# A change to a kernel

A Trainium2 kernel in raw Bass. Each change is traced through the code before it is run; then its result is given, and at the end why.

## The inputs

From the reference program:

~~~python
kernel_name = 'mk_vit_tower_cls_d1_tok_img768_r4_f83ebf'
~~~

The reference program's inputs, by name, type and shape:

~~~text
x: float32 [16, 3, 128, 128]
cls_tok: float32 [1, 1, 192]
L0_tok_W: float32 [192, 768]
L0_tok_b: float32 [192]
L0_attn_qkv_w: float32 [192, 576]
L0_attn_qkv_b: float32 [576]
L0_attn_proj_w: float32 [192, 192]
L0_attn_proj_b: float32 [192]
L0_ffn_Wg: float32 [192, 8]
L0_ffn_bg: float32 [8]
L0_ffn_W1: float32 [8, 192, 768]
L0_ffn_b1: float32 [8, 768]
L0_ffn_W2: float32 [8, 768, 192]
L0_ffn_b2: float32 [8, 192]
~~~

## The kernel

This version passes the check below. Parts that the changes do not touch are left out, as marked.

~~~python
import concourse.bass as bass
from concourse import mybir
from contextlib import ExitStack
F32 = mybir.dt.float32
U32 = mybir.dt.uint32
I32 = mybir.dt.int32
BF16 = mybir.dt.bfloat16
ALU = mybir.AluOpType
ACT = mybir.ActivationFunctionType
AX = mybir.AxisListType
B = 16
C_IN, IMG, PATCH = 3, 128, 16
NPATCH = (IMG // PATCH) ** 2
N = NPATCH + 1
D = 192
DH_, DL_ = 128, D - 128
KT = PATCH * PATCH * C_IN // 128
H, DH = 12, 16
HH = H // 2
CH = HH * DH
VA = DH + 1
XW = N + VA
PAIRS = B // 2
ITERS = 6
E, HID = 8, 768
MT = HID // 128
TILES = PAIRS + 1
NTOK = B * N
ROWS = 128
TOPK = 2
SLOTS = 128
ST = (TOPK * NTOK + E * (SLOTS - 1)) // SLOTS
G = TOPK * TILES
# ... lines 34 to 36 left out
EPS = 1e-5
# ... lines 38 to 40 left out
class Area:
    def __init__(self, tensor):
        self.tensor, self.used = tensor, 0
    def take(self, n):
        self.used += n
        return self.tensor[:, self.used - n:self.used]
    def again(self):
        self.used = 0
def build(nc, xp, cls_tok, tok_w, tok_b, qkv_w, qk_b, v_b, proj_w, proj_b, wg, bg, w1, b1, w2, b2, out):
    ctx = ExitStack()
    with ctx:
        def sb(name, shape, dt=F32):
            return ctx.enter_context(nc.sbuf_tensor(name, shape, dt))
        def sem(name):
            return ctx.enter_context(nc.semaphore(name))
        tokw = sb("tokw", [128, KT, D])
        tokb = sb("tokb", [128, D])
# ... lines 58 to 65 left out
        wg_h = sb("wg_h", [DH_, E])
        wg_l = sb("wg_l", [DL_, E])
        bgb = sb("bgb", [128, E])
        ident = sb("ident", [128, 128])
        ones = sb("ones", [1, N])
        mask = sb("mask", [CH, HH])
        hid = sb("hid", [128, TILES, D])
# ... lines 73 to 80 stand in the diff
        xT_l = sb("xT_l", [DL_, 2, N])
        qT = [front.take(4 * N).rearrange("p (f m n) -> p f m n", f=2, m=2) for s in range(2)]
        kT = [front.take(4 * N)[0:CH].rearrange("p (f m n) -> p f m n", f=2, m=2) for s in range(2)]
        spare = sb("spare", [128, 4 * HH * N])
        kbd = [t.rearrange("p (f m h n) -> p f m h n", f=2, m=2, h=HH) for t in (front.take(4 * HH * N), spare[:, :])]
# ... lines 86 to 91 left out
        wall = sb("wall", [ROWS, B * H, VA])
        csum = sb("csum", [N, B * H])
        mx2 = sb("mx2", [N, 2])
        grow = sb("grow", [1, 4])
# ... lines 96 to 101 stand in the diff
        V = [spare[0:N, HH * N * c:HH * N * (c + 1)].rearrange("p (h n) -> p h n", n=N) for c in range(4)]
        Fin = [area.take(HH * N).rearrange("p (h n) -> p h n", n=N) for c in range(4)]
        den = sb("den", [N, 2, H])
        rden = sb("rden", [N, 2, H])
        ctxv = sb("ctxv", [N, 2, D])
        cT_h = sb("cT_h", [DH_, 2, NPATCH])
# ... lines 108 to 119 stand in the diff
        ysum = area.take(D)
        yout = [area.take(D) for p in range(2)]
# ... lines 122 to 129 stand in the diff
        topf = sb("topf", [128, TILES, TOPK])
        gk = sb("gk", [128, 4, TILES])
        chosen = sb("chosen", [128, TOPK, TILES, E])
# ... lines 133 to 167 left out
        token_of = sb("token_of", [128, 2, TOPK, TILES], BF16)
        npad_row = sb("npad_row", [128, 1])
        tri_e = sb("tri_e", [128, E, E])
        before = sb("before", [128, 128])
        before_b = sb("before_b", [128, 128], BF16)
        ones_b = sb("ones_b", [128, 128], BF16)
        w1h = big[:, 0:E * HID].rearrange("p (e n) -> p e n", e=E)
        w1l = big[0:DL_ + 1, E * HID:2 * E * HID].rearrange("p (e n) -> p e n", e=E)
        w2a = sb("w2a", [128, E, MT * D])
        x2_rows = nc.dram_tensor("x2_rows", (NTOK, D), F32).ap()
        sums = nc.dram_tensor("sums", (NTOK + SLOTS, D), F32).ap()
        sx = [ctx.enter_context(nc.psum_tensor(f"sx{m}", [128, 2, 512], F32)) for m in range(2)]
        bank = [ctx.enter_context(nc.psum_tensor(f"bank{b}", [128, 512], F32)) for b in range(4)]
        half_heads = [sx[m][0:N, :, 0:HH * N].rearrange("p b (h n) -> p b h n", n=N) for m in range(2)]
        gram = [sx[m][0:N, :, 0:HH * XW].rearrange("p b (h n) -> p b h n", n=XW) for m in range(2)]
        HP, HTP = sx
        XP, YP = bank[0], bank[1:3]
        P = [sx[c // 2][0:N, c % 2, 0:HH * N] for c in range(4)]
# ... lines 186 to 196 stand in the diff
            sem(n) for n in ("emb_done", "emb_free", "stat_ok", "mv_ok"))
        eps_ok, sqrt_ok, rstd_ok = (sem(n) for n in ("eps_ok", "sqrt_ok", "rstd_ok"))
        xncls_ok, clsT_done, clsT_ok, xn_ok, xnT_done, xT_ok = (
            sem(n) for n in ("xncls_ok", "clsT_done", "clsT_ok", "xn_ok", "xnT_done", "xT_ok"))
        qk_done, v_done, q_ok, k_ok, kbd_ok, vx_ok = (
            sem(n) for n in ("qk_done", "v_done", "q_ok", "k_ok", "kbd_ok", "vx_ok"))
# ... lines 203 to 209 left out
        t_ok, p1_done, qs_ok, sm_ok, v_ok, p2_done, fin_ok = (
            sems(n, 4) for n in ("t_ok", "p1_done", "qs_ok", "sm_ok", "v_ok", "p2_done", "fin_ok"))
        hb_ok, wv_done, den_ok, rden_ok, ctx_ok, ctxT_done, cT_ok, proj_done, h2_ok, stat2_ok, mv2_ok = (
            sem(n) for n in ("hb_ok", "wv_done", "den_ok", "rden_ok", "ctx_ok", "ctxT_done", "cT_ok", "proj_done",
                             "h2_ok", "stat2_ok", "mv2_ok"))
        eps2_ok, sqrt2_ok, rstd2_ok, x2_ok, x2T_done, x2T_ok = (
            sem(n) for n in ("eps2_ok", "sqrt2_ok", "rstd2_ok", "x2_ok", "x2T_done", "x2T_ok"))
        logit_done, logit_ok, top_ok, topi_ok, topf_ok, gdiff_ok, gexp_ok = (
            sem(n) for n in ("logit_done", "logit_ok", "top_ok", "topi_ok", "topf_ok", "gdiff_ok", "gexp_ok"))
        token_ok, inp_idx_ok, b2_in, ysum_ok, gsplit_ok, found_ok = (
            sem(n) for n in ("token_ok", "inp_idx_ok", "b2_in", "ysum_ok", "gsplit_ok", "found_ok"))
        chosen_ok, count_ok, total_done, rank_done = (
            sem(n) for n in ("chosen_ok", "count_ok", "total_done",
                             "rank_done"))
        sge_ok, in_j_ok, slot_p_ok, in_p_ok, val_ok = (
# ... lines 225 to 232 stand in the diff
            sem(n) for n in ("xe_done", "xe_ok", "l1_done", "h_ok", "hT_done", "hT_ok", "l2_done", "y_ok"))
        block = ctx.enter_context(nc.Block())
# ... lines 235 to 240 stand in the diff
            return [(dram[(2 * t + m) * N + 1:(2 * t + m + 1) * N, :], slice(m * NPATCH, (m + 1) * NPATCH))
                    for m in range(2)]
# ... lines 243 to 272 stand in the diff
        @block.gpsimd
        def _(pool):
            pool.memset(ident[:, :], 0.0).then_inc(ident_zero, 1)
            pool.memset(mask[:, :], 1.0).then_inc(mask_one, 1)
            pool.memset(tri_e[:, :, :], 1.0).then_inc(tri_ok, 1)
            pool.memset(before[:, :], 1.0).then_inc(before_ok, 1)
# ... lines 279 to 281 left out
            for m in range(2):
                pool.wait_ge(eidx_ok, 5 + m)
                pool.iota(i_img[m * NPATCH:(m + 1) * NPATCH, 0:PAIRS], pattern=[[2, PAIRS]], base=m,
                          channel_multiplier=0).then_inc(eidx_ok, 1)
            pool.wait_ge(eidx_ok, 7)
            pool.iota(i_img[:, PAIRS:TILES], pattern=[[0, 1]], base=0, channel_multiplier=1).then_inc(eidx_ok, 1)
            for m in range(2):
                pool.wait_ge(eidx_ok, 8 + m)
                pool.iota(i_tok[m * NPATCH:(m + 1) * NPATCH], pattern=[[0, 1]], base=1,
# ... lines 291 to 298 stand in the diff
            pool.wait_ge(mask_one, 1)
            pool.affine_select(out=mask[:, :], in_=mask[:, :], compare_op=ALU.is_ge, fill=0.0, base=0,
                               pattern=[[-DH, HH]], channel_multiplier=1).then_inc(mask_half, 1)
# ... lines 302 to 306 left out
                               pattern=[[1, E], [-1, E]], channel_multiplier=0).then_inc(tri_ok, 1)
            pool.wait_ge(before_ok, 1)
            pool.affine_select(out=before[:, :], in_=before[:, :], compare_op=ALU.is_ge, fill=0.0, base=-1,
# ... lines 310 to 315 stand in the diff
                    pool.tensor_tensor(
                        kbd[s][0:CH, f], kT[s][:, f].unsqueeze(2).broadcast_to([CH, 2, HH, N]),
                        mask[:, :].unsqueeze(1).unsqueeze(3).broadcast_to([CH, 2, HH, N]), ALU.mult,
# ... lines 319 to 335 left out
            def gather(j):
                if j >= XINS:
                    pool.wait_ge(xe_done, j - XINS + 1)
                pool.indirect_dma_start(out=xin[j % XINS], out_offset=None, in_=x2_rows,
# ... lines 340 to 349 stand in the diff
                    pool.wait_ge(add_out, 16 * j)
                pool.indirect_dma_start(out=sums, out_offset=bass.IndirectOffsetOnAxis(ap=idx_add[:, j:j + 1], axis=0),
                                        in_=yout[j % 2], in_offset=None, compute_op=ALU.add).then_inc(add_out, 16)
# ... lines 353 to 355 left out
        def _(act):
            for dst, src in ((tokb[:, :], tok_b.partition_broadcast(128)),
                             (wqkv_h[:, :], qkv_w[0:DH_, :]), (wqkv_l[:, :], qkv_w[DH_:D, :]),
                             (qkb[:, :], qk_b), (vb[:, :], v_b.partition_broadcast(128)),
                             (wp_h[:, :], proj_w[0:DH_, :]), (wp_l[:, :], proj_w[DH_:D, :]),
                             (pb[:, :], proj_b.partition_broadcast(128)),
                             (wg_h[:, :], wg[0:DH_, :]), (wg_l[:, :], wg[DH_:D, :]),
# ... lines 363 to 370 stand in the diff
            act.wait_ge(clsT_done, 1)
            for k, (dst, rows) in enumerate(((xT_h, DH_), (xT_l, DL_))):
                act.copy(dst[:, :, NPATCH], bank[0][0:rows, k * 16:k * 16 + 2]).then_inc(clsT_ok, 1)
# ... lines 374 to 405 left out
            def attention(i, s, first, more):
                if more:
                    transposed_x(i + 1)
                if not first:
                    transpose_out(i - 1, 1)
                exponential(i, 0)
                if more:
                    qk_out(i + 1, 1 - s)
                if not first:
                    gram_out(i - 1, 1)
                transpose_out(i, 0)
                gram_out(i, 0)
# ... lines 418 to 423 stand in the diff
                attention(2 * ii + 2, 0, False, True)
            attention(PAIRS - 1, 1, False, False)
            transpose_out(PAIRS - 1, 1)
            gram_out(PAIRS - 1, 1)
            def square_out(g):
                for c in range(4):
                    act.wait_ge(p1_done[c], g + 1)
                    act.mul(Qs[c][0:N, :, :].rearrange("p h n -> p (h n)"), P[c], BETA).then_inc(qs_ok[c], 1)
            def context_out(j):
                act.wait_ge(ctxT_done, j + 1)
                for k, (dst, dstc, rows) in enumerate(((cT_h, cTc_h, DH_), (cT_l, cTc_l, DL_))):
                    settled(act)
# ... lines 436 to 456 stand in the diff
                act.wait_ge(xe_done, j + 1)
                if not isinstance(j, int) or j:
                    act.wait_ge(l1_done, j)
                act.copy(xe_h, XP[:, 0:SLOTS]).then_inc(xe_ok, 1)
                act.copy(xe_l[0:DL_], XP[0:DL_, SLOTS:2 * SLOTS]).then_inc(xe_ok, 1)
# ... lines 462 to 473 left out
            hidden_out(ST - 1)
        @block.vector
# ... lines 476 to 508 stand in the diff
                    rows = 128 if t < PAIRS else B
                    dve.bn_aggr(dst[0:rows, t, :], stats[0:rows, t, :]).then_inc(mv_sem, 1)
                dve.wait_ge(mv_sem, TILES)
            with dve.Fori(0, PAIRS // 2) as it:
# ... lines 513 to 526 left out
            dve.tensor_scalar(xncls[:, :], hid[0:B, PAIRS, :], mv[0:B, PAIRS, 0:1], rstd[0:B, PAIRS:TILES],
                              ALU.subtract, ALU.mult).then_inc(xncls_ok, 1)
            def normalise(i):
                if not isinstance(i, int) or i:
                    dve.wait_ge(xnT_done, i)
                dve.tensor_scalar(xn[:, :], hid[:, i, :], mv[:, i, 0:1], rstd[:, i:i + 1] if isinstance(i, int) else
# ... lines 533 to 538 stand in the diff
                                  AX.X, ALU.max).then_inc(rmax_ok, 1)
                dve.wait_ge(rmax_ok, 2 * i + m + 1)
# ... lines 541 to 552 left out
            def column_sums(i, m):
                dve.wait_ge(xtv_ok, 2 * i + m + 1)
                settled(dve)
                dve.tensor_reduce(csum[:, bass.ds((2 * i + m) * H, H)], xtv[m][0:N, :, 0:N],
                                  AX.X, ALU.add).then_inc(csum_ok, 1)
            def attention(i, first, norm):
                maximum(i, 0)
                values(i, 0)
                if not first:
# ... lines 562 to 571 stand in the diff
            attention(PAIRS - 2, False, False)
            attention(PAIRS - 1, False, False)
            column_sums(PAIRS - 1, 1)
            dve.wait_ge(csum_ok, B)
# ... lines 576 to 596 left out
            def middle(g, c):
                dve.wait_ge(qs_ok[c], g + 1)
                dve.scalar_tensor_tensor(Sm[c][0:N, :, :].rearrange("p h n -> p (h n)"),
                                         T[c][0:N, :, :].rearrange("p h n -> p (h n)"), 28.0 * KAPPA, P[c],
                                         ALU.mult, ALU.add).then_inc(sm_ok[c], 1)
            def close(g, c, dst, done):
                dve.wait_ge(p2_done[c], g + 1)
                dve.wait_ge(v_ok[c], g + 1)
                dve.scalar_tensor_tensor(dst[c][0:N, :, :].rearrange("p h n -> p (h n)"),
                                         V[c][:, :, :].rearrange("p h n -> p (h n)"), CV, P[c],
                                         ALU.mult, ALU.add).then_inc(done[c], 1)
            def context(j):
                dve.wait_ge(wv_done, j + 1)
                prod = bank[0][0:N, 0:2 * H * VA].rearrange("p (g v) -> p g v", v=VA)
                dve.tensor_scalar(den[:, :, :].rearrange("p m h -> p (m h)"), prod[:, :, VA - 1],
                                  -0.25 / KAPPA, 1e-8, ALU.mult, ALU.max).then_inc(den_ok, 1)
                dve.wait_ge(den_ok, j + 1)
                dve.reciprocal(rden[:, :, :], den[:, :, :]).then_inc(rden_ok, 1)
                dve.wait_ge(rden_ok, j + 1)
                dve.scalar_tensor_tensor(
# ... lines 617 to 653 stand in the diff
            with dve.Fori(1, PAIRS - 1) as j:
# ... lines 655 to 683 stand in the diff
            dve.tensor_copy(topf[:, :, :], topi[:, :, 0:TOPK]).then_inc(topf_ok, 1)
            dve.wait_ge(topf_ok, 1)
            dve.wait_ge(gexp_ok, 1)
            dve.tensor_scalar(gk[:, 0, :], gk[:, 1, :], 1.0, None, ALU.add).then_inc(gate_step, 1)
# ... lines 688 to 802 left out
        def _(pe):
            def two(dst, st_h, st_l, mv_h, mv_l):
# ... lines 805 to 818 stand in the diff
            pe.transpose(bank[0][:, 0:B], xncls[:, 0:DH_], ident[0:B, 0:B])
            pe.transpose(bank[0][0:DL_, B:2 * B], xncls[:, DH_:D], ident[0:B, 0:B]).then_inc(clsT_done, 1)
            pe.wait_ge(clsT_ok, 2)
            def transpose_x(i):
                pe.wait_ge(xn_ok, i + 1)
                if not isinstance(i, int) or i:
                    pe.wait_ge(xT_ok, 2 * i)
                    pe.wait_ge(k_ok, 2 * i)
                pe.transpose(bank[0][:, 0:128], xn[:, 0:DH_], ident[:, :])
                pe.transpose(bank[0][0:DL_, 128:256], xn[:, DH_:D], ident[:, :]).then_inc(xnT_done, 1)
# ... lines 829 to 843 left out
            def scores(i, s, m):
# ... lines 845 to 850 left out
                for f in range(2):
                    last = pe.matmul(sx[m][0:N, f, 0:HH * N], qT[s][:, f, m, :],
                                     kbd[s][:, f, m, :, :].rearrange("p h n -> p (h n)"), start=True, stop=True)
                last.then_inc(score_done, 1)
            def transposes(i, m):
                pe.wait_ge(exp_ok, 2 * i + m + 1)
                for h in range(H):
                    last = pe.transpose(sx[m][0:N, h // HH, N * (h % HH):N * (h % HH) + N], xexp[m][:, h, :],
                                        ident[0:N, 0:N])
                last.then_inc(xt_done, 1)
            def products(i, m):
                pe.wait_ge(xtv_ok, 2 * i + m + 1)
                pe.wait_ge(vx_ok, 2 * i + m + 1)
                for h in range(H):
# ... lines 865 to 874 stand in the diff
                    project_qk(i + 1)
                if not first:
                    products(i - 1, 1)
                transposes(i, 0)
                if more:
                    project_v(i + 1, 0)
                scores(i, s, 1)
# ... lines 882 to 897 stand in the diff
            pe.wait_ge(ones_ok, 1)
            for a in range(2):
                last = pe.transpose(bank[2][0:1, a * N:a * N + N], mx2[:, a:a + 1], ident[0:N, 0:N])
            last.then_inc(gmaxT_done, 1)
            pe.wait_ge(gscale_ok, 1)
            pe.matmul(bank[2][0:N, 256:257], ones[:, :], grow2[0:1, 1:2], start=True, stop=True).then_inc(gbc_done, 1)
            def square(g, c):
                pe.wait_ge(t_ok[c], g + 1)
                for h in range(HH):
                    last = pe.matmul(P[c][:, N * h:N * h + N], T[c][:, h, :], T[c][:, h, :], start=True, stop=True)
                last.then_inc(p1_done[c], 1)
            def product(g, c):
                pe.wait_ge(qs_ok[c], g + 1)
                pe.wait_ge(sm_ok[c], g + 1)
                for h in range(HH):
                    last = pe.matmul(P[c][:, N * h:N * h + N], Qs[c][:, h, :], Sm[c][:, h, :], start=True, stop=True)
                last.then_inc(p2_done[c], 1)
            def apply(j):
                for c in range(4):
                    pe.wait_ge(fin_ok[c], j + 1)
                    for h in range(HH):
                        n = HH * c + h
                        last = pe.matmul(bank[0][0:N, VA * n:VA * n + VA], Fin[c][:, h, :],
                                         wall[:, bass.ds(2 * H * j + n, 1), :].rearrange("p a v -> p (a v)"),
                                         start=True, stop=True)
                last.then_inc(wv_done, 1)
            def transpose_context(j):
                pe.wait_ge(ctx_ok, j + 1)
                for m in range(2):
                    pe.transpose(bank[1][:, N * m:N * m + N], ctxv[:, m, 0:DH_], ident[0:N, 0:N])
                    last = pe.transpose(bank[1][0:DL_, 130 + N * m:130 + N * m + N], ctxv[:, m, DH_:D],
                                        ident[0:N, 0:N])
                last.then_inc(ctxT_done, 1)
            def project_context(j):
# ... lines 932 to 982 stand in the diff
            rank = bank[1][:, 0:G * E].rearrange("p (g e) -> p g e", e=E)
            pe.matmul(rank, before_b[:, :], chosen_b[:, :, :], start=True, stop=False)
            for g in range(G - 1):
                last = pe.matmul(rank[:, g + 1:G, :], ones_b[:, :],
# ... lines 987 to 989 left out
            def by_slot(dst, values):
                for g in range(G):
                    rows = 128 if g % TILES < PAIRS else B
                    last = pe.matmul(dst, in_p[0:rows, g, :], values[0:rows, g, :], start=(g == 0), stop=(g == G - 1))
# ... lines 994 to 1085 left out
~~~

## The check

Each version is built for the chip and then run in the instruction-level simulator with its race detector on. The run must end, and the outputs must be finite and agree with the reference within bounds. A version can fail by a data race, a semaphore race, a deadlock, NaN or inf, wrong values, a read of memory that it has not written, or a refusal by the build. The simulator fills memory that was never written with NaN and refuses most reads of bytes that still belong to an earlier tile.

## Change 1, to the kernel above

~~~diff
--- before.py
+++ after.py
@@ -73,8 +73,7 @@
         mv = sb("mv", [128, TILES, 2])
         rstd = sb("rstd", [128, TILES])
         stat = sb("stat", [128, TILES, 6])
-        front = Area(sb("front", [128, 2 * (KT * 128 + 2 * H * N + H * XW) + 4 * HH * N + 16 * N]))
-        patch = [front.take(KT * 128).rearrange("p (k n) -> p k n", k=KT) for s in range(2)]
+        front = Area(sb("front", [128, 2 * (2 * H * N + H * XW) + 4 * HH * N + 16 * N]))
         xn = sb("xn", [128, D])
         xncls = sb("xncls", [B, D])
         xT_h = sb("xT_h", [DH_, 2, N])
@@ -96,6 +95,8 @@
         grow2 = sb("grow2", [1, 2])
         cscale = sb("cscale", [N, 1])
         area = Area(sb("area", [ROWS, 16 * HH * N]))
+        patch = [area.take(KT * 128).rearrange("p (k n) -> p k n", k=KT) for t in range(PAIRS)]
+        area.again()
         T = [area.take(HH * N).rearrange("p (h n) -> p h n", n=N) for c in range(4)]
         Qs = [area.take(HH * N).rearrange("p (h n) -> p h n", n=N) for c in range(4)]
         Sm = [area.take(HH * N).rearrange("p (h n) -> p h n", n=N) for c in range(4)]
@@ -108,12 +109,12 @@
         cT_l = sb("cT_l", [DL_, 2, NPATCH])
         cTc_h = sb("cTc_h", [DH_, B])
         cTc_l = sb("cTc_l", [DL_, B])
-        mv2 = sb("mv2", [128, TILES, 2])
-        rstd2 = sb("rstd2", [128, TILES])
-        stat2 = sb("stat2", [128, TILES, 6])
+        stat2 = sb("stat2", [128, 2, 6])
+        mv2 = sb("mv2", [128, 2, 2])
+        std2 = sb("std2", [128, 2])
+        rstd2 = sb("rstd2", [128, 2])
         area.again()
         front.again()
-        x2 = area.take(TILES * D).rearrange("p (t d) -> p t d", d=D)
         hs = area.take(HID)
         hT = area.take(HID).rearrange("p (m n) -> p m n", m=MT)
         xin = [area.take(D) for p in range(XINS)]
@@ -122,8 +123,9 @@
         xe_h = area.take(SLOTS)
         xe_l = area.take(SLOTS)[0:DL_ + 1]
         b2t = front.take(E * D).rearrange("p (e d) -> p e d", e=E)
-        x2T_h = front.take(NTOK)
-        x2T_l = front.take(NTOK)[0:DL_]
+        x2 = [front.take(D) for k in range(2)]
+        x2T_h = front.take(128)
+        x2T_l = front.take(128)[0:DL_]
         logit = sb("logit", [128, TILES, E])
         top = sb("top", [128, TILES, 8])
         topi = sb("topi", [128, TILES, 8], U32)
@@ -186,11 +188,11 @@
         def sems(prefix, n):
             return [sem(f"{prefix}{k}") for k in range(n)]
         w_in, consts_in = sem("w_in"), sem("consts_in")
-        patch_in, cls_in = sems("patch_in", 2), sem("cls_in")
+        patch_in, cls_in = sems("patch_in", PAIRS), sem("cls_in")
         ident_zero, ident_ok, mask_one, mask_half, mask_ok, eidx_ok, tri_ok, before_ok = (
             sem(n) for n in ("ident_zero", "ident_ok", "mask_one", "mask_half", "mask_ok", "eidx_ok", "tri_ok",
                              "before_ok"))
-        zero_ok, tiles_zero = sem("zero_ok"), sem("tiles_zero")
+        zero_ok, rows_zero, tiles_zero = sem("zero_ok"), sem("rows_zero"), sem("tiles_zero")
         ones_ok, mv_init, qbs_ok, logit_zero = (
             sem(n) for n in ("ones_ok", "mv_init", "qbs_ok", "logit_zero"))
         emb_done, emb_free, stat_ok, mv_ok = (
@@ -225,8 +227,8 @@
             sem(n) for n in ("sge_ok", "in_j_ok", "slot_p_ok", "in_p_ok", "val_ok"))
         inv_done, pad_ok, idx_ok, gslot_ok, tcmp_ok, texp_ok, texpi_ok, xones_ok = (
             sem(n) for n in ("inv_done", "pad_ok", "idx_ok", "gslot_ok", "tcmp_ok", "texp_ok", "texpi_ok", "xones_ok"))
-        w2_in, w1_in, x2_out, sums_init, add_out, out_done = (
-            sem(n) for n in ("w2_in", "w1_in", "x2_out", "sums_init", "add_out", "out_done"))
+        w2_in, w1_in, rows_out, add_out, out_done = (
+            sem(n) for n in ("w2_in", "w1_in", "rows_out", "add_out", "out_done"))
         get_in = sems("get_in", XINS)
         scale_step, place_step, gate_step = (sem(n) for n in ("scale_step", "place_step", "gate_step"))
         xe_done, xe_ok, l1_done, h_ok, hT_done, hT_ok, l2_done, y_ok = (
@@ -235,6 +237,8 @@
         CONSTS = 11 * 16
         def settled(eng):
             eng.wait_ge(consts_in, CONSTS)
+        def rows_before(t):
+            return 16 + 64 * t
         def by_row(dram, t):
             if t == PAIRS:
                 return [(dram[0:NTOK, :].rearrange("(i n) d -> i n d", n=N)[:, 0, :], slice(0, B))]
@@ -243,30 +247,34 @@
         @block.sync
         def _(sp):
             sp.dma_start(tokw[:, :, :], tok_w).then_inc(w_in, 16)
-            sp.dma_start(patch[0][:, :, :], xp[0]).then_inc(patch_in[0], 16)
-            sp.dma_start(patch[1][:, :, :], xp[1]).then_inc(patch_in[1], 16)
+            for t in range(PAIRS):
+                sp.dma_start(patch[t][:, :, :], xp[t]).then_inc(patch_in[t], 16)
             sp.dma_start(hid[0:B, PAIRS, :], cls_tok[0, 0:1, :].partition_broadcast(B)).then_inc(cls_in, 16)
-            with sp.Fori(1, PAIRS // 2) as it:
-                for p in range(2):
-                    sp.wait_ge(emb_done, 2 * it + p - 1)
-                    sp.dma_start(patch[p][:, :, :], xp[2 * it + p]).then_inc(patch_in[p], 16)
+            sp.wait_ge(emb_done, PAIRS)
             sp.dma_start(w2a[:, :, :], w2).then_inc(w2_in, 16)
+            sp.wait_ge(consts_in, CONSTS)
+            sp.dma_start(sums[NTOK:NTOK + SLOTS, :], tokb[:, :]).then_inc(rows_out, 16)
             for c in range(4):
-                sp.wait_ge(t_ok[c], ITERS * (PAIRS - 1) + 1)
-            sp.dma_start(w1h, w1[:, 0:DH_, :].rearrange("e p n -> p e n")).then_inc(w1_in, 16)
-            sp.dma_start(w1l[0:DL_], w1[:, DH_:D, :].rearrange("e p n -> p e n")).then_inc(w1_in, 16)
-            sp.dma_start(w1l[DL_:DL_ + 1], b1.rearrange("e n -> (e n)").unsqueeze(0).rearrange(
-                "a (e n) -> a e n", e=E)).then_inc(w1_in, 16)
+                sp.wait_ge(t_ok[c], 1)
             sp.dma_start(b2t, b2.rearrange("e d -> (e d)").partition_broadcast(128).rearrange(
                 "p (e d) -> p e d", e=E)).then_inc(b2_in, 16)
-            for t in range(TILES):
+            def token_rows(t):
                 sp.wait_ge(x2_ok, t + 1)
                 for rows, part in by_row(x2_rows, t):
-                    sp.dma_start(rows, x2[part, t, :]).then_inc(x2_out, 16)
-            for t in range(TILES):
+                    sp.dma_start(rows, x2[t // PAIRS][part, :]).then_inc(rows_out, 16)
                 for rows, part in by_row(sums, t):
-                    sp.dma_start(rows, hid[part, t, :]).then_inc(sums_init, 16)
-            sp.dma_start(sums[NTOK:NTOK + SLOTS, :], hid[:, 0, :]).then_inc(sums_init, 16)
+                    sp.dma_start(rows, hid[part, t, :]).then_inc(rows_out, 16)
+            for t in range(PAIRS - 1):
+                token_rows(t)
+                if t == PAIRS - 3:
+                    for c in range(4):
+                        sp.wait_ge(t_ok[c], ITERS * (PAIRS - 1) + 1)
+                    sp.dma_start(w1h, w1[:, 0:DH_, :].rearrange("e p n -> p e n")).then_inc(w1_in, 16)
+                    sp.dma_start(w1l[0:DL_], w1[:, DH_:D, :].rearrange("e p n -> p e n")).then_inc(w1_in, 16)
+                    sp.dma_start(w1l[DL_:DL_ + 1], b1.rearrange("e n -> (e n)").unsqueeze(0).rearrange(
+                        "a (e n) -> a e n", e=E)).then_inc(w1_in, 16)
+            for t in (PAIRS - 1, PAIRS):
+                token_rows(t)
             sp.wait_ge(add_out, 16 * ST)
             sp.dma_start(out.rearrange("b n d -> (b n) d"), sums[0:NTOK, :]).then_inc(out_done, 16)
             sp.wait_ge(out_done, 16)
@@ -291,8 +299,6 @@
                           channel_multiplier=1).then_inc(eidx_ok, 1)
             pool.wait_ge(eidx_ok, 10)
             pool.iota(i_pad, pattern=[[0, 1]], base=NTOK, channel_multiplier=1).then_inc(eidx_ok, 1)
-            for tile in T + Qs + Sm + Fin:
-                pool.memset(tile[:, :, :], 0.0).then_inc(tiles_zero, 1)
             pool.wait_ge(ident_zero, 1)
             pool.affine_select(out=ident[:, :], in_=ident[:, :], compare_op=ALU.not_equal, fill=1.0, base=0,
                                pattern=[[-1, 128]], channel_multiplier=1).then_inc(ident_ok, 1)
@@ -310,6 +316,15 @@
                                pattern=[[1, 128]], channel_multiplier=-1).then_inc(before_ok, 1)
             pool.wait_ge(eidx_ok, 11)
             pool.tensor_copy(iota_f[:, :], iota_i[:, :]).then_inc(eidx_ok, 1)
+            pool.wait_ge(eidx_ok, 12)
+            for s in range(2):
+                pool.memset(qT[s][CH:ROWS], 0.0).then_inc(rows_zero, 1)
+                pool.memset(kbd[s][CH:ROWS], 0.0).then_inc(rows_zero, 1)
+            pool.wait_ge(rows_zero, 4)
+            pool.memset(wall[:, :, :], 0.0).then_inc(rows_zero, 1)
+            pool.wait_ge(emb_done, PAIRS)
+            for tile in T + Qs + Sm + Fin:
+                pool.memset(tile[:, :, :], 0.0).then_inc(tiles_zero, 1)
             def spread_k(i, s):
                 pool.wait_ge(k_ok, 2 * i + 2)
                 for f in range(2):
@@ -340,10 +355,9 @@
                                         in_offset=bass.IndirectOffsetOnAxis(ap=idx_get[:, j:j + 1], axis=0),
                                         ).then_inc(get_in[j % XINS], 16)
             pool.wait_ge(idx_ok, 2)
-            pool.wait_ge(x2_out, 16 * (2 * PAIRS + 1))
+            pool.wait_ge(rows_out, rows_before(PAIRS) + 32)
             for j in range(XINS):
                 gather(j)
-            pool.wait_ge(sums_init, 16 * (2 * PAIRS + 2))
             for j in range(ST):
                 pool.wait_ge(y_ok, j + 1)
                 if j:
@@ -363,8 +377,6 @@
                              (bgb[:, :], bg.partition_broadcast(128))):
                 act.dma_start(dst, src).then_inc(consts_in, 16)
             act.wait_ge(consts_in, CONSTS)
-            act.wait_ge(zero_ok, 7)
-            act.wait_ge(tiles_zero, 16)
             act.mul(qbs[:, :], qkb[:, 0:2], DH ** -0.5).then_inc(qbs_ok, 1)
             act.wait_ge(eps_ok, 1)
             act.activation(rstd[:, :], rstd[:, :], ACT.Sqrt).then_inc(sqrt_ok, 1)
@@ -418,6 +430,8 @@
                 exponential(i, 1)
             transposed_x(0)
             qk_out(0, 0)
+            act.wait_ge(rows_zero, 5)
+            act.wait_ge(zero_ok, 2)
             attention(0, 0, True, True)
             with act.Fori(0, PAIRS // 2 - 1) as ii:
                 attention(2 * ii + 1, 1, False, True)
@@ -436,21 +450,31 @@
                     src = bank[1][0:rows, 130 * k:130 * k + 130].rearrange("p (m n) -> p m n", m=2)
                     act.copy(dst[:, :, :], src[:, :, 0:NPATCH]).then_inc(cT_ok, 1)
                     act.copy(dstc[:, bass.ds(2 * j, 2)], src[:, :, NPATCH]).then_inc(cT_ok, 1)
+            act.wait_ge(tiles_zero, 16)
             with act.Fori(0, ITERS) as g:
                 square_out(g)
-            with act.Fori(1, PAIRS) as j:
-                with act.Fori(0, ITERS) as it:
-                    square_out(ITERS * j + it)
-                context_out(j - 1)
-            context_out(PAIRS - 1)
-            act.wait_ge(eps2_ok, 1)
-            act.activation(rstd2[:, :], rstd2[:, :], ACT.Sqrt).then_inc(sqrt2_ok, 1)
-            for t in range(TILES):
-                rows = 128 if t < PAIRS else B
+            def deviation(t, k):
+                act.wait_ge(eps2_ok, t + 1)
+                settled(act)
+                act.activation(std2[:, k:k + 1], std2[:, k:k + 1], ACT.Sqrt).then_inc(sqrt2_ok, 1)
+            def transposed_x2(t, rows):
                 act.wait_ge(x2T_done, t + 1)
                 for k, (dst, r) in enumerate(((x2T_h, DH_), (x2T_l, DL_))):
-                    act.copy(dst[:, 128 * t:128 * t + rows],
-                             bank[t % 2][0:r, 128 * k:128 * k + rows]).then_inc(x2T_ok, 1)
+                    act.copy(dst[:, 0:rows], bank[3][0:r, 128 * k:128 * k + rows]).then_inc(x2T_ok, 1)
+            with act.Fori(1, PAIRS) as j:
+                for it in range(ITERS):
+                    square_out(ITERS * j + it)
+                    if it == 1:
+                        context_out(j - 1)
+                    if it == 4:
+                        deviation(j - 1, 0)
+                    if it == 5:
+                        transposed_x2(j - 1, 128)
+            context_out(PAIRS - 1)
+            deviation(PAIRS - 1, 0)
+            deviation(PAIRS, 1)
+            transposed_x2(PAIRS - 1, 128)
+            transposed_x2(PAIRS, B)
             act.wait_ge(gdiff_ok, 1)
             act.activation(gk[:, 1, :], gk[:, 0, :], ACT.Exp).then_inc(gexp_ok, 1)
             def tokens_out(j):
@@ -476,33 +500,17 @@
         def _(dve):
             dve.memset(ones[:, :], 1.0).then_inc(ones_ok, 1)
             dve.memset(mv[:, :, :], 1.0).then_inc(mv_init, 1)
-            dve.memset(mv2[:, :, :], 1.0).then_inc(mv_init, 1)
+            dve.memset(std2[:, :], 1.0).then_inc(mv_init, 1)
             dve.memset(chosen[:, :, :, :], 0.0).then_inc(mv_init, 1)
             dve.memset(ones_b[:, :], 1.0).then_inc(mv_init, 1)
-            dve.wait_ge(before_ok, 2)
-            dve.tensor_copy(before_b[:, :], before[:, :]).then_inc(mv_init, 1)
-            dve.wait_ge(eidx_ok, 12)
-            for r in range(TOPK):
-                dve.tensor_copy(token_of[:, 0, r, :], timg).then_inc(token_ok, 1)
-            dve.memset(token_of[:, 1, :, PAIRS:TILES], 0.0).then_inc(token_ok, 1)
-            dve.tensor_copy(token_of[:, 1, :, 0:PAIRS], ttok.unsqueeze(2).broadcast_to([128, TOPK, PAIRS]),
-                            ).then_inc(token_ok, 1)
-            dve.wait_ge(token_ok, 4)
-            dve.tensor_scalar(npad_row[:, :], pad_row, -1.0, None, ALU.mult).then_inc(pad_ok, 1)
             dve.memset(logit[:, :, :], 0.0).then_inc(logit_zero, 1)
             for m in range(2):
                 dve.memset(xtv[m][:, :, :], 0.0).then_inc(emb_free, 1)
-            for s in range(2):
-                dve.memset(qT[s][CH:ROWS], 0.0).then_inc(zero_ok, 1)
-                dve.memset(kbd[s][CH:ROWS], 0.0).then_inc(zero_ok, 1)
-            dve.memset(wall[:, :, :], 0.0).then_inc(zero_ok, 1)
             dve.wait_ge(emb_free, 2)
             for m in range(2):
                 dve.memset(xtv[m][0:N, :, XW - 1:XW], 1.0).then_inc(zero_ok, 1)
             dve.wait_ge(consts_in, CONSTS)
-            dve.wait_ge(mv_init, 5)
-            dve.wait_ge(tiles_zero, 16)
-            dve.wait_ge(zero_ok, 7)
+            dve.wait_ge(mv_init, 4)
             def mean_variance(stats, dst, stats_sem, mv_sem):
                 dve.wait_ge(stats_sem, TILES)
                 for t in range(TILES):
@@ -533,6 +541,16 @@
                                   rstd[:, bass.ds(i, 1)], ALU.subtract, ALU.mult).then_inc(xn_ok, 1)
             normalise(0)
             normalise(1)
+            dve.wait_ge(before_ok, 2)
+            dve.tensor_copy(before_b[:, :], before[:, :]).then_inc(before_ok, 1)
+            dve.wait_ge(eidx_ok, 12)
+            for r in range(TOPK):
+                dve.tensor_copy(token_of[:, 0, r, :], timg).then_inc(token_ok, 1)
+            dve.memset(token_of[:, 1, :, PAIRS:TILES], 0.0).then_inc(token_ok, 1)
+            dve.tensor_copy(token_of[:, 1, :, 0:PAIRS], ttok.unsqueeze(2).broadcast_to([128, TOPK, PAIRS]),
+                            ).then_inc(token_ok, 1)
+            dve.wait_ge(token_ok, 4)
+            dve.tensor_scalar(npad_row[:, :], pad_row, -1.0, None, ALU.mult).then_inc(pad_ok, 1)
             def maximum(i, m):
                 dve.wait_ge(score_done, 2 * i + m + 1)
                 dve.tensor_reduce(rmax[:, m, :].rearrange("p (f h) -> p f h", f=2), half_heads[m],
@@ -562,10 +580,11 @@
                     column_sums(i - 1, 1)
                     dve.wait_ge(gram_done, 2 * i)
                 values(i, 1)
+                if norm:
+                    normalise(i + 2)
                 maximum(i, 1)
                 column_sums(i, 0)
-                if norm:
-                    normalise(i + 2)
+            dve.wait_ge(zero_ok, 2)
             attention(0, True, True)
             with dve.Fori(1, PAIRS - 2) as i:
                 attention(i, False, True)
@@ -617,37 +636,71 @@
                     ctxv[:, :, :].rearrange("p m (h d) -> p (m h) d", d=DH), prod[:, :, 0:DH], -0.25 / KAPPA,
                     rden[:, :, :].rearrange("p m h -> p (m h)").unsqueeze(2).broadcast_to([N, 2 * H, DH]),
                     ALU.mult, ALU.mult).then_inc(ctx_ok, 1)
-            def residual(j, rows):
-                dve.wait_ge(proj_done, j + 1)
-                dve.tensor_tensor(hid[0:rows, j, :], bank[2][0:rows, 0:D], hid[0:rows, j, :],
+            def residual(t, rows):
+                dve.wait_ge(proj_done, t + 1)
+                dve.tensor_tensor(hid[0:rows, t, :], bank[2][0:rows, 0:D], hid[0:rows, t, :],
                                   ALU.add).then_inc(h2_ok, 1)
-                dve.wait_ge(h2_ok, j + 1)
-                settled(dve)
-                dve.bn_stats(stat2[0:rows, j, :], hid[0:rows, j, :]).then_inc(stat2_ok, 1)
+            def residual_written(t):
+                dve.wait_ge(h2_ok, t + 1)
+            def statistics(t, k, rows):
+                dve.bn_stats(stat2[0:rows, k, :], hid[0:rows, t, :]).then_inc(stat2_ok, 1)
+            def statistics_written(t):
+                dve.wait_ge(stat2_ok, t + 1)
+            def variance(t, k, rows):
+                dve.bn_aggr(mv2[0:rows, k, :], stat2[0:rows, k, :]).then_inc(mv2_ok, 1)
+                dve.wait_ge(mv2_ok, t + 1)
+                dve.tensor_scalar(std2[0:rows, k:k + 1], mv2[0:rows, k, 1:2], EPS, None, ALU.add).then_inc(eps2_ok, 1)
+            def layer_norm(t, k, rows):
+                dve.wait_ge(sqrt2_ok, t + 1)
+                dve.reciprocal(rstd2[0:rows, k:k + 1], std2[0:rows, k:k + 1]).then_inc(rstd2_ok, 1)
+                dve.wait_ge(rstd2_ok, t + 1)
+                if k == 0:
+                    dve.wait_ge(rows_out, rows_before(t))
+                dve.tensor_scalar(x2[k][0:rows, :], hid[0:rows, t, :], mv2[0:rows, k, 0:1], rstd2[0:rows, k:k + 1],
+                                  ALU.subtract, ALU.mult).then_inc(x2_ok, 1)
+            def logits(t, rows):
+                dve.wait_ge(logit_done, t + 1)
+                dve.tensor_tensor(logit[0:rows, t, :], bank[3][0:rows, 256:256 + E], bgb[0:rows, :],
+                                  ALU.add).then_inc(logit_ok, 1)
             def pair(j, tail, more):
                 g0 = ITERS * j
-                for c in range(4):
-                    middle(g0, c)
-                for c in range(4):
-                    close(g0, c, T, t_ok)
-                if tail:
-                    context(j - 1)
-                with dve.Fori(1, ITERS - 1) as it:
+                def middles(g):
                     for c in range(4):
-                        middle(g0 + it, c)
+                        middle(g, c)
+                def closes(g, dst, done):
                     for c in range(4):
-                        close(g0 + it, c, T, t_ok)
-                for c in range(4):
-                    middle(g0 + ITERS - 1, c)
-                for c in range(4):
-                    if more:
+                        close(g, c, dst, done)
+                if not tail:
+                    with dve.Fori(0, ITERS - 1) as it:
+                        middles(g0 + it)
+                        closes(g0 + it, T, t_ok)
+                else:
+                    for it in range(ITERS - 1):
+                        if it == 3:
+                            residual_written(j - 1)
+                        middles(g0 + it)
+                        if it == 3:
+                            statistics(j - 1, 0, 128)
+                            statistics_written(j - 1)
+                        if it == 4:
+                            layer_norm(j - 1, 0, 128)
+                        closes(g0 + it, T, t_ok)
+                        if it == 0:
+                            context(j - 1)
+                        if it == 2:
+                            residual(j - 1, 128)
+                        if it == 3:
+                            variance(j - 1, 0, 128)
+                middles(g0 + ITERS - 1)
+                if more:
+                    for c in range(4):
                         dve.wait_ge(sm_ok[c], g0 + ITERS)
                         start(j + 1, c)
-                for c in range(4):
-                    close(g0 + ITERS - 1, c, Fin, fin_ok)
+                closes(g0 + ITERS - 1, Fin, fin_ok)
                 if tail:
-                    residual(j - 1, 128)
+                    logits(j - 1, 128)
             dve.wait_ge(hb_ok, 2)
+            dve.wait_ge(tiles_zero, 16)
             for c in range(4):
                 start(0, c)
             pair(0, False, True)
@@ -655,29 +708,31 @@
                 pair(j, True, True)
             pair(PAIRS - 1, True, False)
             context(PAIRS - 1)
+            def greatest(tiles):
+                for t in tiles:
+                    dve.max(top[:, t, :], logit[:, t, :]).then_inc(top_ok, 1)
+                dve.wait_ge(top_ok, tiles[-1] + 1)
+                for t in tiles:
+                    dve.max_index(topi[:, t, :], top[:, t, :], logit[:, t, :]).then_inc(topi_ok, 1)
+            dve.wait_ge(logit_zero, 1)
+            dve.wait_ge(logit_ok, PAIRS - 1)
+            greatest(range(PAIRS - 1))
             residual(PAIRS - 1, 128)
             residual(PAIRS, B)
-            mean_variance(stat2, mv2, stat2_ok, mv2_ok)
-            dve.tensor_scalar(rstd2[:, :], mv2[:, :, 1], EPS, None, ALU.add).then_inc(eps2_ok, 1)
-            dve.wait_ge(sqrt2_ok, 1)
-            dve.reciprocal(rstd2[:, :], rstd2[:, :]).then_inc(rstd2_ok, 1)
-            dve.wait_ge(rstd2_ok, 1)
-            for t in range(TILES):
-                rows = 128 if t < PAIRS else B
-                dve.tensor_scalar(x2[0:rows, t, :], hid[0:rows, t, :], mv2[0:rows, t, 0:1],
-                                  rstd2[0:rows, t:t + 1], ALU.subtract, ALU.mult).then_inc(x2_ok, 1)
-            dve.wait_ge(logit_done, 1)
-            dve.wait_ge(logit_zero, 1)
-            lp = bank[3][:, 0:TILES * E].rearrange("p (t e) -> p t e", e=E)
-            dve.tensor_tensor(logit[:, 0:PAIRS, :], lp[:, 0:PAIRS, :],
-                              bgb[:, :].unsqueeze(1).broadcast_to([128, PAIRS, E]), ALU.add).then_inc(logit_ok, 1)
-            dve.tensor_tensor(logit[0:B, PAIRS, :], lp[0:B, PAIRS, :], bgb[0:B, :], ALU.add).then_inc(logit_ok, 1)
-            dve.wait_ge(logit_ok, 2)
-            for t in range(TILES):
-                dve.max(top[:, t, :], logit[:, t, :]).then_inc(top_ok, 1)
-            dve.wait_ge(top_ok, TILES)
-            for t in range(TILES):
-                dve.max_index(topi[:, t, :], top[:, t, :], logit[:, t, :]).then_inc(topi_ok, 1)
+            residual_written(PAIRS - 1)
+            statistics(PAIRS - 1, 0, 128)
+            residual_written(PAIRS)
+            statistics(PAIRS, 1, B)
+            statistics_written(PAIRS - 1)
+            variance(PAIRS - 1, 0, 128)
+            statistics_written(PAIRS)
+            variance(PAIRS, 1, B)
+            layer_norm(PAIRS - 1, 0, 128)
+            layer_norm(PAIRS, 1, B)
+            logits(PAIRS - 1, 128)
+            logits(PAIRS, B)
+            dve.wait_ge(logit_ok, TILES)
+            greatest(range(PAIRS - 1, TILES))
             dve.tensor_tensor(gk[:, 0, :], top[:, :, 1], top[:, :, 0], ALU.subtract).then_inc(gdiff_ok, 1)
             dve.memset(xe_l[DL_:DL_ + 1], 1.0).then_inc(xones_ok, 1)
             dve.wait_ge(topi_ok, TILES)
@@ -805,14 +860,13 @@
                 pe.matmul(dst, st_h, mv_h, start=True, stop=False)
                 return pe.matmul(dst, st_l, mv_l, start=False, stop=True)
             pe.wait_ge(w_in, 16)
-            with pe.Fori(0, PAIRS // 2) as it:
-                for p in range(2):
-                    pe.wait_ge(patch_in[p], 16 * it + 16)
-                    pe.wait_ge(emb_free, 2 * it + p + 1)
-                    for k in range(KT):
-                        last = pe.matmul(bank[p][:, 0:D], patch[p][:, k, :], tokw[:, k, :],
-                                         start=(k == 0), stop=(k == KT - 1))
-                    last.then_inc(emb_done, 1)
+            for t in range(PAIRS):
+                pe.wait_ge(patch_in[t], 16)
+                pe.wait_ge(emb_free, t + 1)
+                for k in range(KT):
+                    last = pe.matmul(bank[t % 2][:, 0:D], patch[t][:, k, :], tokw[:, k, :],
+                                     start=(k == 0), stop=(k == KT - 1))
+                last.then_inc(emb_done, 1)
             pe.wait_ge(ident_ok, 1)
             pe.wait_ge(consts_in, CONSTS)
             pe.wait_ge(xncls_ok, 1)
@@ -865,10 +919,8 @@
                     last = pe.matmul(sx[m][0:N, h // HH, XW * (h % HH):XW * (h % HH) + XW],
                                      xtv[m][:, h, 0:N], xtv[m][:, h, :], start=True, stop=True)
                 last.then_inc(gram_done, 1)
-            def attention(i, s, first, more):
+            def attention(i, s, first, more, more2):
                 scores(i, s, 0)
-                if more:
-                    transpose_x(i + 1)
                 if not first:
                     transposes(i - 1, 1)
                 if more:
@@ -882,16 +934,22 @@
                 products(i, 0)
                 if more:
                     project_v(i + 1, 1)
+                if more2:
+                    transpose_x(i + 2)
             transpose_x(0)
             project_qk(0)
             project_v(0, 0)
             project_v(0, 1)
-            pe.wait_ge(zero_ok, 7)
-            attention(0, 0, True, True)
-            with pe.Fori(0, PAIRS // 2 - 1) as ii:
-                attention(2 * ii + 1, 1, False, True)
-                attention(2 * ii + 2, 0, False, True)
-            attention(PAIRS - 1, 1, False, False)
+            transpose_x(1)
+            pe.wait_ge(rows_zero, 5)
+            pe.wait_ge(zero_ok, 2)
+            attention(0, 0, True, True, True)
+            with pe.Fori(0, PAIRS // 2 - 2) as ii:
+                attention(2 * ii + 1, 1, False, True, True)
+                attention(2 * ii + 2, 0, False, True, True)
+            attention(PAIRS - 3, 1, False, True, True)
+            attention(PAIRS - 2, 0, False, True, False)
+            attention(PAIRS - 1, 1, False, False, False)
             transposes(PAIRS - 1, 1)
             products(PAIRS - 1, 1)
             pe.wait_ge(gmax_ok, 2)
@@ -932,51 +990,48 @@
                 pe.wait_ge(cT_ok, 4 * j + 4)
                 two(bank[2][:, 0:D], cT_h[:, :, :].rearrange("p m n -> p (m n)"),
                     cT_l[:, :, :].rearrange("p m n -> p (m n)"), wp_h[:, :], wp_l[:, :]).then_inc(proj_done, 1)
-            def pair(j, tail):
-                g0 = ITERS * j
+            def transpose_x2(t, k, rows):
+                pe.wait_ge(x2_ok, t + 1)
+                pe.transpose(bank[3][:, 0:rows], x2[k][0:rows, 0:DH_], ident[0:rows, 0:rows])
+                pe.transpose(bank[3][0:DL_, 128:128 + rows], x2[k][0:rows, DH_:D],
+                             ident[0:rows, 0:rows]).then_inc(x2T_done, 1)
+            def router(t, rows):
+                pe.wait_ge(x2T_ok, 2 * t + 2)
+                two(bank[3][0:rows, 256:256 + E], x2T_h[:, 0:rows], x2T_l[:, 0:rows],
+                    wg_h[:, :], wg_l[:, :]).then_inc(logit_done, 1)
+            pe.wait_ge(tiles_zero, 16)
+            with pe.Fori(0, ITERS) as g:
                 for c in range(4):
-                    if tail:
-                        pe.wait_ge(fin_ok[c], j)
-                    square(g0, c)
-                if tail:
-                    apply(j - 1)
+                    square(g, c)
                 for c in range(4):
-                    product(g0, c)
-                with pe.Fori(1, ITERS - 1) as it:
+                    product(g, c)
+            with pe.Fori(1, PAIRS) as j:
+                for it in range(ITERS):
                     for c in range(4):
-                        square(g0 + it, c)
+                        if it == 0:
+                            pe.wait_ge(fin_ok[c], j)
+                        square(ITERS * j + it, c)
+                    if it == 0:
+                        apply(j - 1)
+                    if it == 1:
+                        transpose_context(j - 1)
+                    if it == 2:
+                        project_context(j - 1)
+                    if it == 5:
+                        transpose_x2(j - 1, 0, 128)
                     for c in range(4):
-                        product(g0 + it, c)
-                for c in range(4):
-                    square(g0 + ITERS - 1, c)
-                if tail:
-                    transpose_context(j - 1)
-                for c in range(4):
-                    product(g0 + ITERS - 1, c)
-                if tail:
-                    project_context(j - 1)
-            pair(0, False)
-            with pe.Fori(1, PAIRS) as j:
-                pair(j, True)
+                        product(ITERS * j + it, c)
+                router(j - 1, 128)
             apply(PAIRS - 1)
             transpose_context(PAIRS - 1)
             project_context(PAIRS - 1)
             pe.wait_ge(h2_ok, PAIRS)
             two(bank[2][0:B, 0:D], cTc_h[:, :], cTc_l[:, :], wp_h[:, :], wp_l[:, :]).then_inc(proj_done, 1)
-            for t in range(TILES):
-                rows = 128 if t < PAIRS else B
-                pe.wait_ge(x2_ok, t + 1)
-                if t >= 2:
-                    pe.wait_ge(x2T_ok, 2 * (t - 1))
-                pe.transpose(bank[t % 2][:, 0:rows], x2[0:rows, t, 0:DH_], ident[0:rows, 0:rows])
-                pe.transpose(bank[t % 2][0:DL_, 128:128 + rows], x2[0:rows, t, DH_:D],
-                             ident[0:rows, 0:rows]).then_inc(x2T_done, 1)
-            for t in range(TILES):
-                cols = slice(128 * t, 128 * t + (128 if t < PAIRS else B))
-                pe.wait_ge(x2T_ok, 2 * t + 2)
-                last = two(bank[3][0:cols.stop - cols.start, E * t:E * t + E], x2T_h[:, cols], x2T_l[:, cols],
-                           wg_h[:, :], wg_l[:, :])
-            last.then_inc(logit_done, 1)
+            transpose_x2(PAIRS - 1, 0, 128)
+            router(PAIRS - 1, 128)
+            pe.wait_ge(logit_ok, PAIRS)
+            transpose_x2(PAIRS, 1, B)
+            router(PAIRS, B)
             pe.wait_ge(count_ok, 1)
             pe.matmul(bank[2][:, 0:E], ones_b[:, :], count_b[:, :], start=True, stop=True).then_inc(total_done, 1)
             pe.wait_ge(chosen_ok, 2 * TOPK + 1)
~~~

### Trace

1. Hunks in order.
- Buffers: `patch` moves from `front` (two slots) to `area` (eight); `front` shrinks; `stat2`, `mv2`, `rstd2` get two columns, and `std2` is new; `x2` becomes two `front` slots and `x2T_*` shrink to 128 columns.
- Semaphores: `patch_in` grows to 8, `rows_zero` is new, and `rows_out` replaces `x2_out` and `sums_init`.
- SP: eight patch loads, early `b2t`, `token_rows(t)` per tile, `w1` after tile 5, `sums` tail from `tokb`.
- Pool: clears partitions 96+ of `qT`/`kbd` and all of `wall`; area clears wait for `emb_done`.
- ACT: start waits moved; in the pair loop `context_out` moves to `it == 1`, and `deviation` and `transposed_x2` enter.
- DVE: setup moved, `normalise(i+2)` earlier, LayerNorm 2 and logits per pair, top-k in two parts.
- PE: embedding unrolled, `transpose_x` two ahead, tail work at chosen `it`, bank 3 for x2T and router.

2. Space. KT = 6, so one patch is 768 columns and eight are 6144. `area` has 16*6*65 = 6240. The second layout of `front` uses 1536 + 384 + 256 = 2176 columns before any hidden take. SBUF use falls, and the semaphores rise by 6.

3. Are the patches overwritten too soon? Pool's 16 area clears follow `pool.wait_ge(emb_done, PAIRS)`, which PE raises after the last read of `patch[7]`. DVE, ACT and PE each wait `tiles_zero` 16 before phase 2. Before that no printed line uses the area for anything but patches. Closed.

4. Embedding counts. PE waits `emb_free` t+1: the two `xtv` memsets give 1 and 2, and evacuations give the rest. This is the old 2*it+p+1. `mv_init` now has four increments (mv, std2, chosen, ones_b) and the wait is 4. `before_b` raises `before_ok` to 3 after a wait for 2, and the printed Pool wait is for 1.

5. Does anyone use the Pool-cleared rows early? PE waits `rows_zero` 5 before `scores(0)`. ACT waits it before `attention(0)`; its earlier `qk_out(0, 0)` code is left out, and only partitions 96+ of `qT` are being cleared. DVE never waits `rows_zero`, and `values` (left out) may write `wall`. But `maximum(0, 0)` runs first and waits `score_done` 1, which PE can raise only after `rows_zero` 5. That closes it.

6. Attention pipeline. PE issues `transpose_x(1)` before `attention(0)`; it needs `xn_ok` 2, `xT_ok` 2 and `k_ok` 2. DVE gives `normalise(1)` after `xnT_done` 1, and ACT gives the others through `transposed_x(0)` and `qk_out(0,0)`, now ahead of ACT's waits. Middle trip i=3: `transpose_x(5)` needs `xn_ok` 6 (`normalise(5)` in DVE attention 3, waiting `xnT_done` 5, already raised), `xT_ok` 10 and `k_ok` 10, from ACT attention 3. PE tiles: 2 at i=0, 3..6 in the loop, 7 at `PAIRS - 3`. DVE's loop i=1..5 normalises 3..7. Parities 5→1, 6→0, 7→1 are right.

7. Can ACT overwrite single-buffered `xT` while V is projected? `transposed_x(i+1)` (body left out, its partner semaphore is `xnT_done`) depends on `transpose_x(i+1)`, issued after `project_v(i, 1)`; PE matmuls complete in program order. The bank use of `project_qk` is left out; the `k_ok` guard travels with the transpose.

8. Phase 2 cycle hunt, pair j. it=0: PE squares, `apply(j-1)`, products; DVE closes, then `context`. it=1: PE squares, transposes the context after `ctx_ok` j; ACT squares then `context_out`. it=2: PE `project_context` on `cT_ok` 4j; DVE `residual` after closes. it=3: statistics, closes, `variance` raises `eps2_ok` j. it=4: ACT squares then `deviation`; DVE middles, then `layer_norm`, then closes. it=5: PE squares, waits `x2_ok` j (already raised), transposes, products; ACT squares, then copies. Then the router waits `x2T_ok` 2j and DVE `logits` waits `logit_done` j. No cycle for j=1..7.

9. `rows_out`. Tail is 16, each of tiles 0..7 has four DMAs = 64, tile 8 has two = 32: total 16+512+32 = 560, which equals `rows_before(PAIRS) + 32`. `layer_norm(t)` waits 16+64t. Can a later DMA fill that count? `token_rows(t)` waits `x2_ok` t+1, which follows this wait, so exactly 16+64t has been issued: 16, 272 at t=4, 464 at t=7. Both old reads of `x2[0]` are complete. Tile 8 uses `x2[1]`, written once.

10. SP stall? After tile 5 SP waits `t_ok` 6*7+1 = 43, raised by `start(7)` in pair 6. `layer_norm(5)` is in the same pair, earlier. `layer_norm(6)` is in pair 7 and needs 400, already issued. No deadlock, and `w1` keeps its old guard.

11. `b2t` and `x2` land on `qT`, `kT`, `kbd[0]` (columns 0..2600). `t_ok` 1 comes from `start(0)`, after all scores have been consumed. Closed through `score_done`.

12. Bank 3. PE transpose → ACT copy → router on `x2T_ok` 2t+2 → DVE `logits`. The next transpose waits `x2_ok` t+2, raised by a DVE op queued behind `logits(t)`; VectorE is strict FIFO. For tile 8 that order does not hold, since `layer_norm(8)` precedes `logits(7)`; `pe.wait_ge(logit_ok, PAIRS)` covers it. `x2T_h` is rewritten only after `x2T_done` t+2, behind `router(t)` on PE. Banks 1 and 2: `transpose_context(j)` waits `ctx_ok` j+1, which DVE raises after `residual(j-1)`.

13. Is `logit` clear-then-write ordered? `logit_zero` is awaited only before `greatest`, after `logits(0..6)`. The memset precedes the `xtv` memsets, whose `emb_free` 2 DVE waits on, so it is complete long before. Rows 16+ of tile 8 keep zero.

14. Small RAW pairs: `stat2_ok` t+1 before `bn_aggr`, `mv2_ok` before the add, ACT on `eps2_ok`, reciprocal on `sqrt2_ok`, normalise on `rstd2_ok`. Tail: eps 8, 9; sqrt 8, 9; x2 8, 9. `std2[:, 1]` rows above 16 hold 1.0 from the memset. `greatest` waits `top_ok` 7 then 9; `topi_ok` reaches 9.

15. `sums` tail from `tokb`: finite, [128, 192] = SLOTS rows, outside the rows copied to `out`. Good.

16. Weighing: no fault is met. The riskiest access is the overwrite of `x2[0]` in `layer_norm`, closed by `dve.wait_ge(rows_out, rows_before(t))`; next is bank 3 at tile 8, closed by the `logit_ok` wait. What remains is the unprinted bodies. The forecast is a pass.

Verdict before the run: it passes the check (chance of passing: 83 in 100).

### Result

The version passed the check.

## Why change 1 passed

A near version read memory that it had not written, or went out of bounds:

~~~text
RuntimeError: Attempt to read data for sbuf tensor std2 (id: 50) accessed memory that's partially uninitialized
~~~

From that version to this one:

~~~diff
--- before.py
+++ after.py
@@ -501,5 +501,5 @@
             dve.memset(ones[:, :], 1.0).then_inc(ones_ok, 1)
             dve.memset(mv[:, :, :], 1.0).then_inc(mv_init, 1)
-            dve.memset(mv2[:, :, :], 1.0).then_inc(mv_init, 1)
+            dve.memset(std2[:, :], 1.0).then_inc(mv_init, 1)
             dve.memset(chosen[:, :, :, :], 0.0).then_inc(mv_init, 1)
             dve.memset(ones_b[:, :], 1.0).then_inc(mv_init, 1)
~~~

It could most easily have broken at the class-token tile. `std2` has two columns. `variance(PAIRS, 1, B)` writes only `std2[0:rows, k:k + 1]` with 16 rows, while `deviation(PAIRS, 1)` runs Sqrt over `std2[:, k:k + 1]`, all 128 partitions. Column 0 needs no clear, since every `variance(t, 0, 128)` fills it. In column 1, partitions 16 to 127 have one writer ahead of the in-place Sqrt: `dve.memset(std2[:, :], 1.0)`. Its `mv_init` increment is inside `dve.wait_ge(mv_init, 4)`, ahead of every `eps2_ok` that releases the Sqrt.

The near version cleared `mv2` instead. That clear protects nothing here, because `variance` and `layer_norm` read `mv2[0:rows, ...]` only. Its message names `std2` as "partially uninitialized". The instruction is not named; likely it is the Sqrt of `deviation(PAIRS, 1)`, the only printed read of `std2` wider than the rows written. Before the change, whole `mv2` was cleared, and the whole-tensor add into `rstd2` then filled every row that the Sqrt read.

The deciding rule comes from the message and the stated check: a read such as this Sqrt must find every byte of its operand written, even rows whose results are never used.

On a chip. No chip run of this version is shown, and a pass in the simulator leaves that open.

The trace in hindsight. The forecast was right. Step 14 decided it: "`std2[:, 1]` rows above 16 hold 1.0 from the memset" names the line that the near version lacked, though step 16 ranked `x2[0]` and bank 3 as riskier. Recounted: `rows_out` is 16 + 8*64 + 32 = 560, `t_ok` reaches 1 + 6*7 = 43 at `start(7)`, and `patch` fills 6144 of 6240 columns. Steps 4, 5 and 7 leaned on left-out lines: the embedding evacuations, `values` and `qk_out`, and the bodies of `transposed_x` and `project_qk`. The pass settles those doubts for the simulator only.

To carry over. When per-tile statistics move into a smaller buffer with a short last tile, compare the partitions each instruction reads with those written, and check that the initial clear covers the tensor that is read at full height.
